# A change to a kernel

A Trainium2 kernel in raw Bass. Each change is traced through the code before it is run; then its result is given, and at the end why.

## The inputs

From the reference program:

~~~python
kernel_name = 'mk_xattn_seq_d1_seqx_r4_c5e457'
~~~

The reference program's inputs, by name, type and shape:

~~~text
x: float32 [4, 512, 512]
ctx_2048: float32 [4, 64, 512]
mask_Bx1xSxS2_ff0: float32 [4, 1, 512, 64]
L0_xattn_Wq: float32 [512, 512]
L0_xattn_bq: float32 [512]
L0_xattn_Wk: float32 [512, 128]
L0_xattn_bk: float32 [128]
L0_xattn_Wv: float32 [512, 128]
L0_xattn_bv: float32 [128]
L0_xattn_Wo: float32 [512, 512]
L0_xattn_bo: float32 [512]
L0_xattn_gamma: float32 [512]
L0_xattn_beta: float32 [512]
~~~

## The kernel

This version passes the check below. Parts that the changes do not touch are left out, as marked.

~~~python
from contextlib import ExitStack
import numpy as np
import concourse.bass as bass
from concourse import mybir
ALU = mybir.AluOpType
ACT = mybir.ActivationFunctionType
AX = mybir.AxisListType
F32 = mybir.dt.float32
F32R = mybir.dt.float32r
BF16 = mybir.dt.bfloat16
P = 128
B, L, S, D = 4, 512, 64, 512
NH, KVH = 32, 8
HD = D // NH
NC = D // P
HPC = NH // NC
KPC = KVH // NC
PAIRS = HPC // 2
GRP = NH // KVH
BLK = 32
NB = L // BLK
EPS = 1e-6
SCALE = 0.25
# ... lines 24 to 42 stand in the diff
            return ctx.enter_context(nc.sbuf_tensor(name, shape, dt))
        def sem(name):
            return ctx.enter_context(nc.semaphore(name))
        const = sb("const", [P, C_ALL])
# ... lines 47 to 58 left out
        wo_hi = sb("wo_hi", [P, NC, D], F32R)
        wo_lo = sb("wo_lo", [P, NC, D], F32R)
        xt_raw = sb("xt_raw", [P, NC, L])
# ... lines 62 to 66 left out
        k_rep = sb("k_rep", [P, B, 2, KVH, S])
        k_blk = sb("k_blk", [P, 2, KVH, GRP, S], F32R)
        v_rows = sb("v_rows", [P, B, P])
        v_blk = sb("v_blk", [P, KVH, 2, HD])
        mask_raw = sb("mask_raw", [P, L])
# ... lines 72 to 90 stand in the diff
        y = sb("y", [P, NC, D])
        stats = sb("stats", [P, NC, 6])
# ... lines 93 to 97 left out
        ps_s = ctx.enter_context(nc.psum_tensor("ps_s", [P, PAIRS, L], F32))
        ps_o = ctx.enter_context(nc.psum_tensor("ps_o", [P, L], F32))
        ps_z = ctx.enter_context(nc.psum_tensor("ps_z", [P, L], F32))
        ps_w = ctx.enter_context(nc.psum_tensor("ps_w", [P, 2, L], F32))
# ... lines 102 to 106 left out
        x_in = [sem(f"x_in{k}") for k in range(NC)]
        mask_in = sem("mask_in")
# ... lines 109 to 123 left out
        x_lo_ready = sem("x_lo_ready")
        k_ready = sem("k_ready")
        v_ready = sem("v_ready")
        mask_rounded = sem("mask_rounded")
        mask_ready = sem("mask_ready")
# ... lines 129 to 137 stand in the diff
        shifted = sem("shifted")
        exp_done = sem("exp_done")
        pv_done = sem("pv_done")
        o_copied = sem("o_copied")
        z_read = sem("z_read")
# ... lines 143 to 148 stand in the diff
        o_hi_ready = sem("o_hi_ready")
        o_lo_ready = sem("o_lo_ready")
        res_ready = sem("res_ready")
        resid_done = sem("resid_done")
        stats_done = sem("stats_done")
# ... lines 154 to 164 left out
        def _(sp):
# ... lines 166 to 171 left out
            for h in range(2):
                sp.dma_start(mask_raw[h * S:(h + 1) * S, :], mask_t[0]).then_inc(mask_in, 16)
            sp.dma_start(bo_sb[:], row(bo).broadcast_to([P, D])).then_inc(vec_in, 16)
            sp.dma_start(gamma_sb[:], row(gamma).broadcast_to([P, D])).then_inc(vec_in, 16)
            sp.dma_start(beta_sb[:], row(beta).broadcast_to([P, D])).then_inc(vec_in, 16)
            for t in range(NC):
                sp.dma_start(res_x[:, t, :], wo[t * P:(t + 1) * P, :]).then_inc(res_in[t], 16)
# ... lines 179 to 206 stand in the diff
                sp.wait_ge(y_dma[t], 16 * (B + 1))
        @block.tensor
# ... lines 209 to 222 stand in the diff
                    wl = wq_lo[:, k, c * P:(c + 1) * P]
                    mm(dst, wh, x_hi[:, k, :], start=k == 0, stop=False)
                    mm(dst, wh, x_lo[:, k, :], start=False, stop=False)
                    last = mm(dst, wl, x_hi[:, k, :], start=False, stop=k == NC - 1)
                last.then_inc(item_done, 1)
            def spread_item(bt, c, bank, free=None):
                pe.wait_ge(rsum_ready, bt + 1)
                if free:
                    pe.wait_ge(*free)
# ... lines 232 to 247 stand in the diff
                pe.wait_ge(q_read, i + 1)
                pe.wait_ge(k_ready, i + 1)
                if c == 0:
                    pe.wait_ge(mask_ready, b + 1)
                for j in range(PAIRS):
# ... lines 253 to 255 left out
                    q = q_parts[:, c % 2, j // 2, :]
                    mm(ps_s[:, j, :], k_blk[:, 0, kv, g:g + 2, :], q, start=True, stop=False, skip_group_check=True)
                    mm(ps_s[:, j, :], k_blk[:, 1, kv, g:g + 2, :], q, start=False, stop=False, skip_group_check=True)
                    last = mm(ps_s[:, j, :], const_r[:, C_MASK:C_MASK + P], mask_parts[:],
                              start=False, stop=True, skip_group_check=True)
# ... lines 261 to 272 stand in the diff
                if not (isinstance(i, int) and i == 0):
                    pe.wait_ge(o_copied, i)
                if c == 0:
                    pe.wait_ge(v_ready, b + 1)
                    if not isinstance(b, int) or b > 0:
                        pe.wait_ge(z_read, b)
                for j in range(PAIRS):
                    mm(ps_o[BLK * j:BLK * (j + 1), :], v_blk[:, KPC * c + j // 2, :, :], probs[:, c % 2, j, :],
                       start=True, stop=True)
                for j in range(PAIRS):
                    last = mm(ps_z[BLK * j:BLK * (j + 1), :], const[:, C_SUM + c * BLK:C_SUM + (c + 1) * BLK],
                              probs[:, c % 2, j, :], start=c == 0, stop=c == NC - 1, skip_group_check=True)
                last.then_inc(pv_done, 1)
            pe.wait_ge(k_in, 4 * 16)
            for k in range(NC):
                last = mm(ps_o[:, 0:B * S], wk_sb[:, k, :], ctx_sb[:, k, :], start=k == 0, stop=k == NC - 1)
            last.then_inc(kt_done, 1)
            pe.wait_ge(v_in, 16)
            for b in range(B):
                for k in range(NC):
                    for h in range(2):
                        last = mm(ps_z[h * S:(h + 1) * S, b * P:(b + 1) * P], ctx_sb[:, k, b * S:(b + 1) * S],
# ... lines 295 to 297 left out
            for part, parts in enumerate((kt_hi, kt_lo)):
                pe.wait_ge(kt_split, part + 1)
                if part:
                    pe.wait_ge(rep_copied_a, 1)
                    pe.wait_ge(rep_copied_d, 1)
                for kv in range(KVH):
                    last = mm(ps_s[:, kv // 2, (kv % 2) * B * S:(kv % 2 + 1) * B * S],
# ... lines 305 to 361 stand in the diff
            for k in range(NC):
                act.dma_start(y[:, k, :], wq[k * P:(k + 1) * P, :]).then_inc(y_dma[k], 16)
            act.dma_start(wv_sb[:], wv.rearrange("(k p) n -> p k n", p=P)).then_inc(v_in, 16)
            act.dma_start(bv_sb[:], row(bv).broadcast_to([P, P])).then_inc(vec_in, 16)
            go = nc.scalar.activation
            def x_high(b, k):
                act.wait_ge(x_in[k], 16 * (b + 1))
                go(x_hi[:, k, :], xt_raw[:, k, :], ACT.Copy).then_inc(x_hi_ready, 1)
            def mask_round(b):
# ... lines 371 to 388 stand in the diff
                    go(probs[:, c % 2, 2 * g:2 * g + 2, :], ps_s[:, 2 * g:2 * g + 2, :], ACT.Exp).then_inc(exp_done, 1)
# ... lines 390 to 413 stand in the diff
                go(k_rep[:, :, part, 0:4, :].rearrange("p b h s -> p h b s"),
                   ps_s[:, 0:2, :].rearrange("p k (e b s) -> p (k e) b s", e=2, b=B), ACT.Copy).then_inc(rep_copied_a, 1)
            for k in range(NC):
# ... lines 417 to 470 stand in the diff
                scale(B - 1, t)
# ... lines 472 to 528 stand in the diff
            def mean_of(t):
                v.bn_aggr(mean_var[:, t, :], stats[:, t, :]).then_inc(mean_done, 1)
            def times_gamma(bt, t):
# ... lines 532 to 550 stand in the diff
            v.tensor_copy(kt_hi[:], kt[:]).then_inc(kt_split, 1)
            dve.wait_ge(kt_split, 1)
            v.tensor_tensor(kt_lo[:], kt[:], kt_hi[:].bitcast(F32), ALU.subtract).then_inc(kt_split, 1)
            for part in range(2):
                dve.wait_ge(rep_done, part + 1)
                v.tensor_copy(k_rep[:, :, part, 4:8, :].rearrange("p b h s -> p h b s"),
                              ps_s[:, 2:4, :].rearrange("p k (e b s) -> p (k e) b s", e=2, b=B)).then_inc(rep_copied_d, 1)
            for k in range(NC):
# ... lines 559 to 561 left out
                v.tensor_tensor(wq_lo[:, k, :], y[:, k, :], wq_hi[:, k, :].bitcast(F32), ALU.subtract).then_inc(wq_lo_ready, 1)
                dve.wait_ge(x_hi_ready, k + 1)
                v.tensor_tensor(x_lo[:, k, :], xt_raw[:, k, :], x_hi[:, k, :].bitcast(F32), ALU.subtract).then_inc(x_lo_ready, 1)
            dve.wait_ge(v_done, 1)
            dve.wait_ge(vec_in, 5 * 16)
            v.tensor_tensor(v_rows[:], ps_z[:].rearrange("p (b n) -> p b n", b=B),
# ... lines 568 to 608 stand in the diff
            def k_blocks(b, c):
                kv = slice(KPC * c, KPC * (c + 1))
                head = const[:, C_HEAD:C_HEAD + GRP].rearrange("p (o g r) -> p o g r", o=1, r=1).broadcast_to([P, KPC, GRP, S])
                for part in range(2):
                    src = k_rep[:, b, part, kv, :] if isinstance(b, int) else \
                        k_rep[:, bass.ds(b, 1), part, kv, :].rearrange("p o h s -> p (o h) s")
                    last = gp.tensor_tensor(k_blk[:, part, kv, :, :],
                                            src.rearrange("p h (o s) -> p h o s", o=1).broadcast_to([P, KPC, GRP, S]),
                                            head, ALU.mult)
                last.then_inc(k_ready, 1)
            def v_blocks(b):
                src = v_rows[:, b, :] if isinstance(b, int) else v_rows[:, bass.ds(b, 1), :].rearrange("p o n -> p (o n)")
                half = const[:, C_HALF:C_HALF + 2].rearrange("p (o h r) -> p o h r", o=1, r=1).broadcast_to([P, KVH, 2, HD])
                gp.tensor_tensor(v_blk[:], src.rearrange("p (k o d) -> p k o d", k=KVH, o=1).broadcast_to([P, KVH, 2, HD]),
                                 half, ALU.mult).then_inc(v_ready, 1)
            def x_low(b, k):
                pool.wait_ge(x_hi_ready, 4 * b + k + 1)
# ... lines 626 to 632 stand in the diff
            def inv_std(bt, t):
                m = 4 * bt + t + 1
                pool.wait_ge(mean_done, m)
                gp.tensor_tensor(var_eps[:, t:t + 1], mean_var[:, t, 1:2], eps[:], ALU.add).then_inc(eps_done, 1)
                pool.wait_ge(eps_done, m)
                gp.tensor_tensor(rstd[:, t:t + 1], var_eps[:, t:t + 1], neg_half[:], ALU.pow).then_inc(rstd_done, 1)
            def add_beta(bt, t):
                pool.wait_ge(scaled, 4 * bt + t + 1)
                gp.tensor_tensor(y[:, t, :], y[:, t, :], beta_sb[:], ALU.add).then_inc(y_ready, 1)
# ... lines 642 to 648 left out
            for c in range(NC):
                k_blocks(0, c)
            pool.wait_ge(v_copied, 1)
# ... lines 652 to 713 stand in the diff
    for part in range(2):
        for h in range(2):
            c[part * S + np.arange(S), C_MASK + h * S + np.arange(S)] = 1
# ... lines 717 to 759 left out
~~~

## The check

Each version is built for the chip and then run in the instruction-level simulator with its race detector on. The run must end, and the outputs must be finite and agree with the reference within bounds. A version can fail by a data race, a semaphore race, a deadlock, NaN or inf, wrong values, a read of memory that it has not written, or a refusal by the build. The simulator fills memory that was never written with NaN and refuses most reads of bytes that still belong to an earlier tile.

## Change 1, to the kernel above

~~~diff
--- before.py
+++ after.py
@@ -24,19 +24,27 @@
 C_MASK, C_SPREAD = 0, P
 C_ROUNDED = C_SPREAD + NC * P
 C_ID, C_MAX = C_ROUNDED, C_ROUNDED + P
-C_SUM = C_MAX + 2 * P
+C_SUM = C_MAX + PAIRS * P
 C_HEAD = C_SUM + NC * BLK
 C_HALF = C_HEAD + GRP
 C_ALL = C_HALF + 2
-ITEMS = ["Q1", "Q2", "R0", "R1", "R2", "R3", "Q3", "O0", "O1", "O2", "O3", "Q0"]
-def item(b, name, tail, last=False):
-    if last:
-        return 12 * B - 8 + ["R0", "R1", "R2", "R3", "O0", "O1", "O2", "O3"].index(name)
-    if not tail:
-        return ["Q1", "Q2", "Q3", "Q0"].index(name) + 1
-    return 12 * b - 7 + ITEMS.index(name)
-def bank_of(name, tail, last=False):
-    return item(1, name, tail, last) % 2
+ITEMS = {
+    "lead": ["Q0", "Q1", "Q2"],
+    "first": ["Q3", "Q0", "Q1", "Q2", "R0", "R1", "R2", "R3"],
+    "loop": ["Q3", "O0", "Q0", "O1", "Q1", "O2", "Q2", "O3", "R0", "R1", "R2", "R3"],
+    "last": ["Q3", "O0", "O1", "O2", "O3", "R0", "R1", "R2", "R3"],
+}
+BEFORE = len(ITEMS["lead"]) + len(ITEMS["first"])
+PER_LOOP = len(ITEMS["loop"])
+def item(b, name, part):
+    at = ITEMS[part].index(name)
+    if part == "lead":
+        return at
+    if part == "first":
+        return len(ITEMS["lead"]) + at
+    return PER_LOOP * b - PER_LOOP + BEFORE + at
+def bank_of(name, part):
+    return item(1, name, part) % 2
 def cross_attention(nc, x_t, x_n, ctx_t, mask_t, wq, bq, wk, bk, wv, bv, wo, bo, gamma, beta, consts, out):
     with ExitStack() as ctx:
         def sb(name, shape, dt=F32):
@@ -72,19 +80,18 @@
         mask_rnd = sb("mask_rnd", [P, L], F32R)
         mask_parts = sb("mask_parts", [P, L], F32R)
         q_parts = sb("q_parts", [P, 2, 2, L], F32R)
-        blk_max = sb("blk_max", [P, 2, 2 * NB])
-        oth_max = sb("oth_max", [P, 2, 2 * NB])
-        tok_max = sb("tok_max", [P, 2, 2 * NB])
-        max_rest = sb("max_rest", [P, 2, 2 * NB])
-        max_cols = sb("max_cols", [P, 2, NB, BLK], BF16)
-        max_rows = sb("max_rows", [P, 2, L], BF16)
-        neg_pick = sb("neg_pick", [P, 2 * P], BF16)
+        blk_max = sb("blk_max", [P, PAIRS, NB])
+        oth_max = sb("oth_max", [P, PAIRS, NB])
+        tok_max = sb("tok_max", [P, PAIRS, NB])
+        max_rest = sb("max_rest", [P, PAIRS, NB])
+        max_cols = sb("max_cols", [P, NB, BLK], BF16)
+        max_rows = sb("max_rows", [P, L], BF16)
+        neg_pick = sb("neg_pick", [P, PAIRS * P], BF16)
         probs = sb("probs", [P, 2, PAIRS, L])
-        o_raw = sb("o_raw", [P, NC, L])
+        o_sb = sb("o_sb", [P, NC, L])
         rsum = sb("rsum", [P, L])
         rsum_hi = sb("rsum_hi", [P, L], F32R)
         rsum_lo = sb("rsum_lo", [P, L], F32R)
-        o_norm = sb("o_norm", [P, 2, L])
         o_hi = sb("o_hi", [P, NC, L], F32R)
         o_lo = sb("o_lo", [P, NC, L], F32R)
         res_x = sb("res_x", [P, NC, D])
@@ -129,9 +136,7 @@
         scores_done = sem("scores_done")
         max_done = sem("max_done")
         oth_copied = sem("oth_copied")
-        tok_max_done = sem("tok_max_done")
         max_top_done = sem("max_top_done")
-        max_rest_done = sem("max_rest_done")
         max_mid_done = sem("max_mid_done")
         max_low_done = sem("max_low_done")
         max_ready = sem("max_ready")
@@ -143,6 +148,7 @@
         rsum_hi_done = sem("rsum_hi_done")
         rsum_ready = sem("rsum_ready")
         item_done = sem("item_done")
+        last_out_done = sem("last_out_done")
         q_read = sem("q_read")
         q_hi_done = sem("q_hi_done")
         norm_done = sem("norm_done")
@@ -179,28 +185,30 @@
             def store(bt, t):
                 sp.wait_ge(y_ready, 4 * bt + t + 1)
                 sp.dma_start(out[bass.ds((bt * NC + t) * P, P), :], y[:, t, :]).then_inc(y_dma[t], 16)
-            def batch(b, tail, nxt):
-                if nxt:
-                    sp.wait_ge(x_lo_ready, 4 * b + 4)
-                    for k in range(NC):
-                        sp.dma_start(xt_raw[:, k, :], x_t[b + 1, k] if isinstance(b, int) else
-                                     x_t[bass.ds(b + 1, 1), k].rearrange("o p n -> (o p) n")).then_inc(x_in[k], 16)
-                    sp.wait_ge(mask_ready, b + 1)
-                    for h in range(2):
-                        sp.dma_start(mask_raw[h * S:(h + 1) * S, :], mask_t[b + 1] if isinstance(b, int) else
-                                     mask_t[bass.ds(b + 1, 1)].rearrange("o p n -> (o p) n")).then_inc(mask_in, 16)
+            def load_next(b):
+                sp.wait_ge(x_lo_ready, 4 * b + 4)
+                for k in range(NC):
+                    sp.dma_start(xt_raw[:, k, :], x_t[b + 1, k] if isinstance(b, int) else
+                                 x_t[bass.ds(b + 1, 1), k].rearrange("o p n -> (o p) n")).then_inc(x_in[k], 16)
+                sp.wait_ge(mask_ready, b + 1)
+                for h in range(2):
+                    sp.dma_start(mask_raw[h * S:(h + 1) * S, :], mask_t[b + 1] if isinstance(b, int) else
+                                 mask_t[bass.ds(b + 1, 1)].rearrange("o p n -> (o p) n")).then_inc(mask_in, 16)
+            def tails(b, part):
                 for t in range(NC):
-                    if tail:
+                    if part != "first":
                         sp.wait_ge(resid_done, 4 * b - 4 + t + 1)
                     else:
                         sp.wait_ge(wo_lo_ready, t + 1)
                     sp.dma_start(res_x[:, t, :], x_n[bass.ds((b * NC + t) * P, P), :]).then_inc(res_in[t], 16)
-                    if tail:
+                    if part != "first":
                         store(b - 1, t)
-            batch(0, tail=False, nxt=True)
+            load_next(0)
+            tails(0, "first")
             with sp.Fori(1, B - 1) as b:
-                batch(b, tail=True, nxt=True)
-            batch(B - 1, tail=True, nxt=False)
+                load_next(b)
+                tails(b, "loop")
+            tails(B - 1, "last")
             for t in range(NC):
                 store(B - 1, t)
             for t in range(NC):
@@ -209,14 +217,12 @@
         def _(pe):
             mm = nc.tensor.matmul
             def q_item(b, c, bank, free=None):
-                if c == 0 and not isinstance(b, int):
-                    pe.wait_ge(x_lo_ready, 4 * b + 4)
                 dst = ps_w[:, bank, :]
                 if free:
                     pe.wait_ge(*free)
                 for k in range(NC):
-                    if c == 0 and isinstance(b, int):
-                        if b == 0:
+                    if c == 0:
+                        if isinstance(b, int) and b == 0:
                             pe.wait_ge(wq_lo_ready, k + 1)
                         pe.wait_ge(x_lo_ready, 4 * b + k + 1)
                     wh = wq_hi[:, k, c * P:(c + 1) * P]
@@ -232,16 +238,18 @@
                 sel = const_r[:, C_SPREAD + c * P:C_SPREAD + (c + 1) * P]
                 mm(ps_w[:, bank, :], sel, rsum_hi[:], start=True, stop=False)
                 mm(ps_w[:, bank, :], sel, rsum_lo[:], start=False, stop=True).then_inc(item_done, 1)
+            def out_products(dst, c, t):
+                oh = o_hi[:, c, t * P:(t + 1) * P]
+                ol = o_lo[:, c, t * P:(t + 1) * P]
+                mm(dst, oh, wo_hi[:, c, :], start=c == 0, stop=False, skip_group_check=True)
+                mm(dst, oh, wo_lo[:, c, :], start=False, stop=False, skip_group_check=True)
+                return mm(dst, ol, wo_hi[:, c, :], start=False, stop=c == NC - 1, skip_group_check=True)
             def out_item(bt, t, bank, free=None):
                 if free:
                     pe.wait_ge(*free)
                 pe.wait_ge(o_lo_ready, 4 * bt + 4)
                 for c in range(NC):
-                    oh = o_hi[:, c, t * P:(t + 1) * P]
-                    ol = o_lo[:, c, t * P:(t + 1) * P]
-                    mm(ps_w[:, bank, :], oh, wo_hi[:, c, :], start=c == 0, stop=False)
-                    mm(ps_w[:, bank, :], oh, wo_lo[:, c, :], start=False, stop=False)
-                    last = mm(ps_w[:, bank, :], ol, wo_hi[:, c, :], start=False, stop=c == NC - 1)
+                    last = out_products(ps_w[:, bank, :], c, t)
                 last.then_inc(item_done, 1)
             def scores(b, c):
                 i = 4 * b + c
@@ -261,12 +269,12 @@
                     if j % 2 == 1:
                         last.then_inc(scores_done, 1)
             def shift(b, c):
-                for g in range(2):
-                    pe.wait_ge(max_ready, 2 * (4 * b + c) + g + 1)
-                    for j in range(2):
-                        last = mm(ps_s[:, 2 * g + j, :], neg_pick[:, j * P:(j + 1) * P],
-                                  max_rows[:, g, :], start=False, stop=True, skip_group_check=True)
-                    last.then_inc(shifted, 1)
+                pe.wait_ge(max_ready, 4 * b + c + 1)
+                for j in range(PAIRS):
+                    last = mm(ps_s[:, j, :], neg_pick[:, j * P:(j + 1) * P], max_rows[:],
+                              start=False, stop=True, skip_group_check=True)
+                    if j % 2 == 1:
+                        last.then_inc(shifted, 1)
             def values(b, c):
                 i = 4 * b + c
                 pe.wait_ge(exp_done, 2 * i + 2)
@@ -305,57 +313,73 @@
                               pick[:, kv * P:(kv + 1) * P], parts[:],
                               start=True, stop=True)
                 last.then_inc(rep_done, 1)
-            q_item(0, 0, 0)
+            q_item(0, 0, bank_of("Q0", "lead"))
             pe.wait_ge(rep_copied_a, 2)
             pe.wait_ge(rep_copied_d, 2)
-            def batch(b, tail, nxt):
-                def bank(name):
-                    return bank_of(name, tail)
-                bt = b - 1
-                scores(b, 0)
-                q_item(b, 1, bank("Q1"))
-                shift(b, 0)
-                if tail:
-                    values(bt, NC - 1)
-                scores(b, 1)
-                q_item(b, 2, bank("Q2"))
-                if tail:
-                    spread_item(bt, 0, bank("R0"))
-                shift(b, 1)
-                values(b, 0)
-                if tail:
-                    spread_item(bt, 1, bank("R1"), (q_read, 4 * b + 3))
-                    spread_item(bt, 2, bank("R2"), (norm_done, 4 * bt + 1))
-                    spread_item(bt, 3, bank("R3"), (norm_done, 4 * bt + 2))
+            def pair_of_steps(b, part):
+                tail = part == "loop"
+                scores(b + 1, 0)
+                q_item(b + 1, 1, bank_of("Q1", part))
+                if tail:
+                    out_item(b - 1, 2, bank_of("O2", part), (resid_done, 4 * b - 2))
+                shift(b + 1, 0)
+                if part != "lead":
+                    values(b, 3)
+                scores(b + 1, 1)
+                q_item(b + 1, 2, bank_of("Q2", part))
+                if tail:
+                    out_item(b - 1, 3, bank_of("O3", part), (resid_done, 4 * b - 1))
+                shift(b + 1, 1)
+                if part == "loop":
+                    spread_item(b, 0, bank_of("R0", part), (q_read, 4 * b + 7))
+                    spread_item(b, 1, bank_of("R1", part), (resid_done, 4 * b))
+                elif part == "first":
+                    spread_item(b, 0, bank_of("R0", part))
+                    spread_item(b, 1, bank_of("R1", part), (q_read, 4 * b + 7))
+                values(b + 1, 0)
+                if part != "lead":
+                    spread_item(b, 2, bank_of("R2", part), (norm_done, 4 * b + 1))
+                    spread_item(b, 3, bank_of("R3", part), (norm_done, 4 * b + 2))
+            def iteration(b, part):
+                tail = part != "first"
                 scores(b, 2)
-                q_item(b, 3, bank("Q3"), (norm_done, 4 * bt + 3) if tail else None)
-                if tail:
-                    out_item(bt, 0, bank("O0"))
+                q_item(b, 3, bank_of("Q3", part), (norm_done, 4 * b - 1) if tail else None)
+                if tail:
+                    out_item(b - 1, 0, bank_of("O0", part))
                 shift(b, 2)
                 values(b, 1)
-                if tail:
-                    out_item(bt, 1, bank("O1"), (q_read, 4 * b + 4))
                 scores(b, 3)
-                if tail:
-                    out_item(bt, 2, bank("O2"), (resid_done, 4 * bt + 1))
+                if part != "last":
+                    q_item(b + 1, 0, bank_of("Q0", part))
+                if tail:
+                    out_item(b - 1, 1, bank_of("O1", part), (resid_done, 4 * b - 3) if part == "loop" else None)
+                if part == "last":
+                    out_item(b - 1, 2, bank_of("O2", part), (resid_done, 4 * b - 3))
                 shift(b, 3)
                 values(b, 2)
-                if tail:
-                    out_item(bt, 3, bank("O3"), (resid_done, 4 * bt + 2))
-                if nxt:
-                    q_item(b + 1, 0, bank("Q0"), (resid_done, 4 * bt + 3) if tail else None)
-            batch(0, tail=False, nxt=True)
+                if part == "last":
+                    out_item(b - 1, 3, bank_of("O3", part), (resid_done, 4 * b - 2))
+                else:
+                    pair_of_steps(b, part)
+            pair_of_steps(-1, "lead")
+            iteration(0, "first")
             pe.wait_ge(wo_lo_ready, NC)
             with pe.Fori(1, B - 1) as b:
-                batch(b, tail=True, nxt=True)
-            batch(B - 1, tail=True, nxt=False)
-            bt = B - 1
-            values(bt, NC - 1)
+                iteration(b, "loop")
+            iteration(B - 1, "last")
+            b = B - 1
+            values(b, 3)
             for c in range(NC):
-                spread_item(bt, c, bank_of(f"R{c}", True, True),
-                            (resid_done, 4 * bt - 1 + c) if c < 2 else (norm_done, 4 * bt - 1 + c))
-            for t in range(NC):
-                out_item(bt, t, bank_of(f"O{t}", True, True), (resid_done, 4 * bt - 1 + t) if t >= 2 else None)
+                spread_item(b, c, bank_of(f"R{c}", "last"),
+                            (resid_done, 4 * b - 1 + c) if c < 2 else (norm_done, 4 * b - 1 + c))
+            pe.wait_ge(exp_done, 8 * B)
+            for c, tiles in ((0, range(NC)), (1, range(NC)), *(((2, 3), (t,)) for t in range(NC))):
+                for k in (c,) if isinstance(c, int) else c:
+                    pe.wait_ge(o_lo_ready, 4 * b + k + 1)
+                    for t in tiles:
+                        last = out_products(ps_s[:, t, :], k, t)
+                if not isinstance(c, int):
+                    last.then_inc(last_out_done, 1)
         @block.scalar
         def _(act):
             act.dma_start(wk_sb[:], wk.rearrange("(k p) n -> p k n", p=P)).then_inc(k_in, 16)
@@ -371,18 +395,12 @@
                 act.wait_ge(mask_in, 32 * (b + 1))
                 go(mask_parts[0:S, :], mask_raw[0:S, :], ACT.Copy)
                 go(mask_rnd[S:P, :], mask_raw[S:P, :], ACT.Copy).then_inc(mask_rounded, 1)
-            def q_high(b, c, n):
+            def q_high(b, c, n, bank):
                 act.wait_ge(item_done, n + 1)
                 for h in range(2):
                     r = slice(h * 64, h * 64 + 64)
-                    go(q_parts[r, c % 2, h, :], ps_w[r, q_bank[c], :], ACT.Identity,
+                    go(q_parts[r, c % 2, h, :], ps_w[r, bank, :], ACT.Identity,
                        bias=bq_sb[r, c:c + 1]).then_inc(q_hi_done, 1)
-            def other_blocks(b, c):
-                for g in range(2):
-                    act.wait_ge(max_done, 2 * (4 * b + c) + g + 1)
-                    for h in range(2):
-                        last = go(oth_max[64 * h:64 * h + 32, g, :], blk_max[64 * h + 32:64 * h + 64, g, :], ACT.Copy)
-                    last.then_inc(oth_copied, 1)
             def exps(b, c):
                 for g in range(2):
                     act.wait_ge(shifted, 2 * (4 * b + c) + g + 1)
@@ -390,24 +408,20 @@
             def copy_out(b, c, again):
                 act.wait_ge(pv_done, 4 * b + c + 1)
                 if again:
-                    act.wait_ge(norm_done, 4 * b - 4 + c + 1)
-                go(o_raw[:, c, :], ps_o[:], ACT.Copy).then_inc(o_copied, 1)
+                    act.wait_ge(o_lo_ready, 4 * b - 4 + c + 1)
+                go(o_sb[:, c, :], ps_o[:], ACT.Copy).then_inc(o_copied, 1)
             def o_high(bt, c):
                 act.wait_ge(norm_done, 4 * bt + c + 1)
-                go(o_hi[:, c, :], o_norm[:, c % 2, :], ACT.Copy).then_inc(o_hi_ready, 1)
+                go(o_hi[:, c, :], o_sb[:, c, :], ACT.Copy).then_inc(o_hi_ready, 1)
             def scale(bt, t):
                 act.wait_ge(gamma_done, 4 * bt + t + 1)
                 act.wait_ge(rstd_done, 4 * bt + t + 1)
                 go(y[:, t, :], y[:, t, :], ACT.Copy, scale=rstd[:, t:t + 1]).then_inc(scaled, 1)
-            q_bank = {}
-            def banks(tail):
-                q_bank.update({1: bank_of("Q1", tail), 2: bank_of("Q2", tail), 3: bank_of("Q3", tail),
-                               0: bank_of("Q0", tail)})
             act.wait_ge(k_in, 4 * 16)
             go(pick.rearrange("p (h o d) -> p h o d", h=KVH, d=HD),
                const[:, C_ID:C_ID + P].rearrange("p (h o d) -> p h o d", h=KVH, o=1).broadcast_to([P, KVH, P // HD, HD]),
                ACT.Copy)
-            go(neg_pick[:], const[:, C_MAX:C_MAX + 2 * P], ACT.Copy)
+            go(neg_pick[:], const[:, C_MAX:C_MAX + PAIRS * P], ACT.Copy)
             go(const_r[:], const[:, 0:C_ROUNDED], ACT.Copy).then_inc(const_rounded, 1)
             for part in range(2):
                 act.wait_ge(rep_done, part + 1)
@@ -417,54 +431,59 @@
                 x_high(0, k)
             mask_round(0)
             act.wait_ge(vec_in, 5 * 16)
-            q_bank[0] = 0
-            q_high(0, 0, 0)
-            def batch(b, tail, nxt):
-                banks(tail)
-                other_blocks(b, 0)
-                q_high(b, 1, item(b, "Q1", tail))
-                exps(b, 0)
-                if tail:
-                    copy_out(b - 1, NC - 1, again=False)
-                other_blocks(b, 1)
-                q_high(b, 2, item(b, "Q2", tail))
-                exps(b, 1)
-                if not tail:
+            q_high(0, 0, item(0, "Q0", "lead"), bank_of("Q0", "lead"))
+            def pair_of_steps(b, part):
+                tail = part == "loop"
+                q_high(b + 1, 1, item(b, "Q1", part), bank_of("Q1", part))
+                exps(b + 1, 0)
+                if part != "lead":
+                    copy_out(b, 3, again=tail)
+                if tail:
+                    scale(b - 1, 1)
+                q_high(b + 1, 2, item(b, "Q2", part), bank_of("Q2", part))
+                if tail:
+                    scale(b - 1, 2)
+                exps(b + 1, 1)
+                if part != "lead":
+                    o_high(b, 0)
+                    o_high(b, 1)
+                copy_out(b + 1, 0, again=part != "lead")
+                if part != "lead":
+                    o_high(b, 2)
+                    o_high(b, 3)
+                if tail:
+                    scale(b - 1, 3)
+            def iteration(b, part):
+                tail = part != "first"
+                q_high(b, 3, item(b, "Q3", part), bank_of("Q3", part))
+                if part != "last":
+                    x_high(b + 1, 0)
+                    x_high(b + 1, 1)
+                exps(b, 2)
+                copy_out(b, 1, again=tail)
+                if part != "last":
+                    x_high(b + 1, 2)
+                    x_high(b + 1, 3)
+                    q_high(b + 1, 0, item(b, "Q0", part), bank_of("Q0", part))
+                    mask_round(b + 1)
+                exps(b, 3)
+                copy_out(b, 2, again=tail)
+                if tail:
+                    scale(b - 1, 0)
+                if part == "first":
                     for k in range(NC):
                         act.wait_ge(res_in[k], 16)
                         go(wo_hi[:, k, :], res_x[:, k, :], ACT.Copy).then_inc(wo_hi_ready, 1)
-                if tail:
-                    o_high(b - 1, 0)
-                copy_out(b, 0, again=tail)
-                if tail:
-                    for c in range(1, NC):
-                        o_high(b - 1, c)
-                other_blocks(b, 2)
-                q_high(b, 3, item(b, "Q3", tail))
-                exps(b, 2)
-                copy_out(b, 1, again=tail)
-                if nxt:
-                    for k in range(NC):
-                        x_high(b + 1, k)
-                if tail:
-                    scale(b - 1, 0)
-                other_blocks(b, 3)
-                if tail:
-                    scale(b - 1, 1)
-                exps(b, 3)
-                copy_out(b, 2, again=tail)
-                if nxt:
-                    mask_round(b + 1)
-                if nxt:
-                    q_high(b + 1, 0, item(b, "Q0", tail))
-                if tail:
-                    scale(b - 1, 2)
-                    scale(b - 1, 3)
-            batch(0, tail=False, nxt=True)
+                if part != "last":
+                    pair_of_steps(b, part)
+            pair_of_steps(-1, "lead")
+            iteration(0, "first")
             with act.Fori(1, B - 1) as b:
-                batch(b, tail=True, nxt=True)
-            batch(B - 1, tail=True, nxt=False)
-            copy_out(B - 1, NC - 1, again=False)
+                iteration(b, "loop")
+            iteration(B - 1, "last")
+            for t in range(1, NC):
+                scale(B - 2, t)
+            copy_out(B - 1, 3, again=True)
             for c in range(NC):
                 o_high(B - 1, c)
             for t in range(NC):
@@ -472,57 +491,77 @@
         @block.vector
         def _(dve):
             v = nc.vector
-            def q_low(b, c, n, bank):
+            def q_low(b, c, bank):
                 for h in range(2):
                     r, o = slice(h * 64, h * 64 + 64), slice(64 - h * 64, 128 - h * 64)
                     dve.wait_ge(q_hi_done, 2 * (4 * b + c) + h + 1)
                     last = v.scalar_tensor_tensor(q_parts[o, c % 2, h, :], ps_w[r, bank, :], bq_sb[r, c:c + 1],
                                                   q_parts[r, c % 2, h, :].bitcast(F32), ALU.add, ALU.subtract)
                 last.then_inc(q_read, 1)
-            def maxima(b, c):
+            def maxima(b, c, tile=None):
+                i = 4 * b + c
+                cols = max_cols[:, :, 0:3 * PAIRS].rearrange("p n (j e) -> p j n e", e=3)
                 for g in range(2):
-                    G = 2 * (4 * b + c) + g
-                    cols = max_cols[:, g, :, 0:6].rearrange("p n (j e) -> p j n e", e=3)
-                    tok = tok_max[:, g, :].rearrange("p (j n) -> p j n", j=2)
-                    rest = max_rest[:, g, :].rearrange("p (j n) -> p j n", j=2)
-                    dve.wait_ge(scores_done, G + 1)
-                    v.tensor_reduce(blk_max[:, g, :], ps_s[:, 2 * g:2 * g + 2, :].rearrange(
-                        "p j (n r) -> p (j n) r", r=BLK), AX.X, ALU.max, apply_transpose=True).then_inc(max_done, 1)
-                    dve.wait_ge(max_done, G + 1)
-                    dve.wait_ge(oth_copied, G + 1)
-                    v.tensor_tensor(tok_max[:, g, :], blk_max[:, g, :], oth_max[:, g, :], ALU.max).then_inc(tok_max_done, 1)
-                    dve.wait_ge(tok_max_done, G + 1)
-                    v.tensor_copy(cols[:, :, :, 0], tok).then_inc(max_top_done, 1)
-                    dve.wait_ge(max_top_done, G + 1)
-                    v.tensor_tensor(rest, tok, cols[:, :, :, 0], ALU.subtract).then_inc(max_rest_done, 1)
-                    dve.wait_ge(max_rest_done, G + 1)
-                    v.tensor_copy(cols[:, :, :, 1], rest).then_inc(max_mid_done, 1)
-                    dve.wait_ge(max_mid_done, G + 1)
-                    v.tensor_tensor(cols[:, :, :, 2], rest, cols[:, :, :, 1], ALU.subtract).then_inc(max_low_done, 1)
-                    dve.wait_ge(max_low_done, G + 1)
-                    v.transpose(max_rows[:, g, :], max_cols[:, g, :, :].rearrange("p n e -> p (n e)")).then_inc(max_ready, 1)
+                    dve.wait_ge(scores_done, 2 * i + g + 1)
+                    if tile and g == 0:
+                        dve.wait_ge(stats_done, 4 * tile[0] + tile[1] + 1)
+                    v.tensor_reduce(blk_max[:, 2 * g:2 * g + 2, :], ps_s[:, 2 * g:2 * g + 2, :].rearrange(
+                        "p j (n r) -> p j n r", r=BLK), AX.X, ALU.max, apply_transpose=True).then_inc(max_done, 1)
+                    if tile and g == 0:
+                        mean_of(tile[1])
+                dve.wait_ge(max_done, 2 * i + 2)
+                for h in range(2):
+                    last = v.tensor_copy(oth_max[64 * h:64 * h + 32, :, :], blk_max[64 * h + 32:64 * h + 64, :, :])
+                last.then_inc(oth_copied, 1)
+                dve.wait_ge(oth_copied, i + 1)
+                v.tensor_tensor(tok_max[:], blk_max[:], oth_max[:], ALU.max)
+                v.tensor_tensor(cols[:, :, :, 0], blk_max[:], oth_max[:], ALU.max).then_inc(max_top_done, 1)
+                dve.wait_ge(max_top_done, i + 1)
+                v.tensor_tensor(max_rest[:], tok_max[:], cols[:, :, :, 0], ALU.subtract)
+                v.tensor_tensor(cols[:, :, :, 1], tok_max[:], cols[:, :, :, 0], ALU.subtract).then_inc(max_mid_done, 1)
+                dve.wait_ge(max_mid_done, i + 1)
+                v.tensor_tensor(cols[:, :, :, 2], max_rest[:], cols[:, :, :, 1], ALU.subtract).then_inc(max_low_done, 1)
+                dve.wait_ge(max_low_done, i + 1)
+                v.transpose(max_rows[:], max_cols[:].rearrange("p n e -> p (n e)")).then_inc(max_ready, 1)
             def mask_low(b):
                 dve.wait_ge(mask_rounded, b + 1)
                 v.tensor_tensor(mask_parts[S:P, :], mask_raw[S:P, :], mask_rnd[S:P, :].bitcast(F32),
                                 ALU.subtract).then_inc(mask_ready, 1)
-            def reciprocals(b):
+            def reciprocals(b, tile=None):
                 dve.wait_ge(pv_done, 4 * b + 4)
+                if tile:
+                    dve.wait_ge(stats_done, 4 * tile[0] + tile[1] + 1)
                 v.reciprocal(rsum[:], ps_z[:]).then_inc(z_read, 1)
+                if tile:
+                    mean_of(tile[1])
+            def split_reciprocals(b):
                 dve.wait_ge(z_read, b + 1)
                 v.tensor_copy(rsum_hi[:], rsum[:]).then_inc(rsum_hi_done, 1)
                 dve.wait_ge(rsum_hi_done, b + 1)
                 v.tensor_tensor(rsum_lo[:], rsum[:], rsum_hi[:].bitcast(F32), ALU.subtract).then_inc(rsum_ready, 1)
-            def normalise(bt, c, n, bank):
-                dve.wait_ge(item_done, n + 1)
-                dve.wait_ge(o_copied, 4 * bt + c + 1)
-                if c >= 2:
-                    dve.wait_ge(o_lo_ready, 4 * bt + c - 1)
-                v.tensor_tensor(o_norm[:, c % 2, :], ps_w[:, bank, :], o_raw[:, c, :], ALU.mult).then_inc(norm_done, 1)
-            def residual(bt, t, n, bank):
-                dve.wait_ge(item_done, n + 1)
+            def normalise(b, c, part, tile=None):
+                dve.wait_ge(item_done, item(b, f"R{c}", part) + 1)
+                dve.wait_ge(o_copied, 4 * b + c + 1)
+                if tile:
+                    dve.wait_ge(stats_done, 4 * tile[0] + tile[1] + 1)
+                v.tensor_tensor(o_sb[:, c, :], ps_w[:, bank_of(f"R{c}", part), :], o_sb[:, c, :],
+                                ALU.mult).then_inc(norm_done, 1)
+                if tile:
+                    mean_of(tile[1])
+            def residual(bt, t, part, tile=None):
+                if part == "end":
+                    dve.wait_ge(last_out_done, t + 1)
+                    proj = ps_s[:, t, :]
+                else:
+                    dve.wait_ge(item_done, item(bt + 1, f"O{t}", part) + 1)
+                    proj = ps_w[:, bank_of(f"O{t}", part), :]
                 dve.wait_ge(res_ready, 4 * bt + t + 1)
                 dve.wait_ge(y_dma[t], 16 * (bt + 1))
-                v.tensor_tensor(y[:, t, :], ps_w[:, bank, :], res_x[:, t, :], ALU.add).then_inc(resid_done, 1)
+                if tile:
+                    dve.wait_ge(stats_done, 4 * tile[0] + tile[1] + 1)
+                v.tensor_tensor(y[:, t, :], proj, res_x[:, t, :], ALU.add).then_inc(resid_done, 1)
+                if tile:
+                    mean_of(tile[1])
             def statistics(bt, t):
                 dve.wait_ge(resid_done, 4 * bt + t + 1)
                 v.bn_stats(stats[:, t, :], y[:, t, :]).then_inc(stats_done, 1)
@@ -532,19 +571,6 @@
                 dve.wait_ge(mean_done, 4 * bt + t + 1)
                 v.scalar_tensor_tensor(y[:, t, :], y[:, t, :], mean_var[:, t, 0:1], gamma_sb[:],
                                        ALU.subtract, ALU.mult).then_inc(gamma_done, 1)
-            def norm_pair(bt, t, n0, n1, between=None):
-                residual(bt, t, *n0)
-                statistics(bt, t)
-                dve.wait_ge(stats_done, 4 * bt + t + 1)
-                residual(bt, t + 1, *n1)
-                mean_of(t)
-                statistics(bt, t + 1)
-                if between:
-                    between()
-                dve.wait_ge(stats_done, 4 * bt + t + 2)
-                times_gamma(bt, t)
-                mean_of(t + 1)
-                times_gamma(bt, t + 1)
             dve.wait_ge(kt_done, 1)
             v.tensor_scalar(kt[:], ps_o[:, 0:B * S], bk_sb[:], SCALE, ALU.add, ALU.mult).then_inc(kt_added, 1)
             dve.wait_ge(kt_added, 1)
@@ -568,41 +594,76 @@
                             bv_sb[:].rearrange("p (o n) -> p o n", o=1).broadcast_to([P, B, P]), ALU.add).then_inc(v_copied, 1)
             dve.wait_ge(zeroed, 2)
             mask_low(0)
-            q_low(0, 0, 0, 0)
-            def batch(b, tail, nxt):
-                def n(name):
-                    return item(b, name, tail), bank_of(name, tail)
-                maxima(b, 0)
-                q_low(b, 1, *n("Q1"))
-                if tail:
-                    reciprocals(b - 1)
-                maxima(b, 1)
-                q_low(b, 2, *n("Q2"))
-                if tail:
-                    for c in range(NC):
-                        normalise(b - 1, c, *n(f"R{c}"))
+            q_low(0, 0, bank_of("Q0", "lead"))
+            def pair_of_steps(b, part):
+                tail = part == "loop"
+                maxima(b + 1, 0, (b - 1, 1) if tail else None)
+                q_low(b + 1, 1, bank_of("Q1", part))
+                if tail:
+                    times_gamma(b - 1, 1)
+                    residual(b - 1, 2, part)
+                    statistics(b - 1, 2)
+                if part != "lead":
+                    reciprocals(b, (b - 1, 2) if tail else None)
+                maxima(b + 1, 1)
+                if part != "lead":
+                    split_reciprocals(b)
+                q_low(b + 1, 2, bank_of("Q2", part))
+                if tail:
+                    residual(b - 1, 3, part)
+                    times_gamma(b - 1, 2)
+                    statistics(b - 1, 3)
+                if part != "lead":
+                    normalise(b, 0, part, (b - 1, 3) if tail else None)
+                    normalise(b, 1, part)
+                    if tail:
+                        times_gamma(b - 1, 3)
+                    normalise(b, 2, part)
+                    normalise(b, 3, part)
+            def iteration(b, part):
+                tail = part != "first"
                 maxima(b, 2)
-                q_low(b, 3, *n("Q3"))
-                if tail:
-                    norm_pair(b - 1, 0, n("O0"), n("O1"))
-                maxima(b, 3)
-                if nxt:
+                q_low(b, 3, bank_of("Q3", part))
+                if tail:
+                    residual(b - 1, 0, part)
+                    statistics(b - 1, 0)
+                maxima(b, 3, (b - 1, 0) if tail else None)
+                if part != "last":
                     mask_low(b + 1)
-                if tail and nxt:
-                    norm_pair(b - 1, 2, n("O2"), n("O3"), between=lambda: q_low(b + 1, 0, *n("Q0")))
-                elif tail:
-                    norm_pair(b - 1, 2, n("O2"), n("O3"))
-                else:
-                    q_low(b + 1, 0, *n("Q0"))
-            batch(0, tail=False, nxt=True)
+                    q_low(b + 1, 0, bank_of("Q0", part))
+                if tail:
+                    times_gamma(b - 1, 0)
+                    residual(b - 1, 1, part)
+                    statistics(b - 1, 1)
+                if part != "last":
+                    pair_of_steps(b, part)
+            pair_of_steps(-1, "lead")
+            iteration(0, "first")
             with dve.Fori(1, B - 1) as b:
-                batch(b, tail=True, nxt=True)
-            batch(B - 1, tail=True, nxt=False)
-            reciprocals(B - 1)
-            for c in range(NC):
-                normalise(B - 1, c, item(B, f"R{c}", True, True), bank_of(f"R{c}", True, True))
-            for t in (0, 2):
-                norm_pair(B - 1, t, *((item(B, f"O{u}", True, True), bank_of(f"O{u}", True, True)) for u in (t, t + 1)))
+                iteration(b, "loop")
+            iteration(B - 1, "last")
+            b = B - 1
+            residual(b - 1, 2, "last", (b - 1, 1))
+            statistics(b - 1, 2)
+            residual(b - 1, 3, "last", (b - 1, 2))
+            times_gamma(b - 1, 1)
+            reciprocals(b)
+            statistics(b - 1, 3)
+            split_reciprocals(b)
+            times_gamma(b - 1, 2)
+            normalise(b, 0, "last", (b - 1, 3))
+            normalise(b, 1, "last")
+            normalise(b, 2, "last")
+            normalise(b, 3, "last")
+            times_gamma(b - 1, 3)
+            for t in range(NC):
+                residual(b, t, "end", (b, t - 1) if t else None)
+                statistics(b, t)
+                if t:
+                    times_gamma(b, t - 1)
+            dve.wait_ge(stats_done, 4 * b + 4)
+            mean_of(3)
+            times_gamma(b, 3)
         @block.gpsimd
         def _(pool):
             gp = nc.gpsimd
@@ -626,7 +687,7 @@
                 gp.tensor_tensor(x_lo[:, k, :], xt_raw[:, k, :], x_hi[:, k, :].bitcast(F32), ALU.subtract).then_inc(x_lo_ready, 1)
             def o_low(bt, c):
                 pool.wait_ge(o_hi_ready, 4 * bt + c + 1)
-                gp.tensor_tensor(o_lo[:, c, :], o_norm[:, c % 2, :], o_hi[:, c, :].bitcast(F32), ALU.subtract).then_inc(o_lo_ready, 1)
+                gp.tensor_tensor(o_lo[:, c, :], o_sb[:, c, :], o_hi[:, c, :].bitcast(F32), ALU.subtract).then_inc(o_lo_ready, 1)
             def add_bo(bt, t):
                 pool.wait_ge(res_in[t], 16 * (bt + 2))
                 gp.tensor_tensor(res_x[:, t, :], res_x[:, t, :], bo_sb[:], ALU.add).then_inc(res_ready, 1)
@@ -652,62 +713,74 @@
             pool.wait_ge(zeroed, 4)
             v_blocks(0)
             pool.wait_ge(vec_in, 5 * 16)
-            def batch(b, tail, nxt):
-                def blocks(c):
-                    pool.wait_ge(scores_done, 2 * (4 * b + c) + 2)
-                    k_blocks(b + 1, c)
-                if nxt:
-                    blocks(0)
-                if tail:
-                    for t in range(NC):
-                        add_bo(b - 1, t)
-                    pool.wait_ge(pv_done, 4 * b)
-                    v_blocks(b)
-                if nxt:
-                    blocks(1)
-                if tail:
-                    for c in range(NC):
-                        o_low(b - 1, c)
+            def blocks(b, c):
+                pool.wait_ge(scores_done, 8 * b + 2 * c + 2)
+                k_blocks(b + 1, c)
+            def pair_of_steps(b, part):
+                tail = part == "loop"
+                blocks(b, 2)
+                if tail:
+                    inv_std(b - 1, 1)
+                    add_beta(b - 1, 1)
+                pool.wait_ge(pv_done, 4 * b + 4)
+                v_blocks(b + 1)
+                if tail:
+                    inv_std(b - 1, 2)
+                blocks(b, 3)
+                if tail:
+                    add_beta(b - 1, 2)
+                for c in range(NC):
+                    o_low(b, c)
+                if tail:
+                    inv_std(b - 1, 3)
+                    add_beta(b - 1, 3)
+            def iteration(b, part):
+                tail = part != "first"
+                if part != "last":
+                    blocks(b, 0)
+                if tail:
+                    add_bo(b - 1, 0)
+                    add_bo(b - 1, 1)
+                if part != "last":
+                    for k in range(NC):
+                        x_low(b + 1, k)
+                    blocks(b, 1)
+                if tail:
+                    add_bo(b - 1, 2)
+                    add_bo(b - 1, 3)
+                    inv_std(b - 1, 0)
+                    add_beta(b - 1, 0)
                 else:
                     for k in range(NC):
                         pool.wait_ge(wo_hi_ready, k + 1)
                         gp.tensor_tensor(wo_lo[:, k, :], res_x[:, k, :], wo_hi[:, k, :].bitcast(F32),
                                          ALU.subtract).then_inc(wo_lo_ready, 1)
-                if nxt:
-                    blocks(2)
-                    for k in range(NC):
-                        x_low(b + 1, k)
-                if tail:
-                    inv_std(b - 1, 0)
-                    inv_std(b - 1, 1)
-                if nxt:
-                    blocks(3)
-                if tail:
-                    add_beta(b - 1, 0)
-                    add_beta(b - 1, 1)
-                    inv_std(b - 1, 2)
-                if tail:
-                    add_beta(b - 1, 2)
-                    inv_std(b - 1, 3)
-                    add_beta(b - 1, 3)
-            batch(0, tail=False, nxt=True)
+                if part != "last":
+                    pair_of_steps(b, part)
+            iteration(0, "first")
             with pool.Fori(1, B - 1) as b:
-                batch(b, tail=True, nxt=True)
-            batch(B - 1, tail=True, nxt=False)
+                iteration(b, "loop")
+            iteration(B - 1, "last")
+            b = B - 1
+            for t in (1, 2):
+                inv_std(b - 1, t)
+                add_beta(b - 1, t)
             for t in range(NC):
-                add_bo(B - 1, t)
+                add_bo(b, t)
+            inv_std(b - 1, 3)
             for c in range(NC):
-                o_low(B - 1, c)
+                o_low(b, c)
+            add_beta(b - 1, 3)
             for t in range(NC):
-                inv_std(B - 1, t)
+                inv_std(b, t)
                 if t:
-                    add_beta(B - 1, t - 1)
-            add_beta(B - 1, NC - 1)
+                    add_beta(b, t - 1)
+            add_beta(b, NC - 1)
 def constants():
     c = np.zeros((P, C_ALL), np.float32)
     r = np.arange(P)
     c[r, C_ID + r] = 1
-    for j in range(2):
+    for j in range(PAIRS):
         for h in range(2):
             for part in range(3):
                 c[64 * h + 3 * j + part, C_MAX + j * P + 64 * h:C_MAX + j * P + 64 * (h + 1)] = -1
~~~

### Trace

1. Hunks in order.
- Constants: `C_MAX` widened to PAIRS*P; `item`/`bank_of` renumbered into lead, first, loop and last.
- Buffers: maxima tiles hold four pairs; `o_raw` and `o_norm` merge into `o_sb`; `last_out_done` is new, `tok_max_done` and `max_rest_done` go.
- SP: `load_next` and `tails`.
- PE: waits in `q_item`, `out_products`, `shift`, a new item order, and last products into `ps_s`.
- ACT: `other_blocks` gone, `copy_out` guarded by `o_lo_ready`, new order and epilogue.
- DVE: `maxima` over both groups, `tile` hooks, in-place `normalise`, new epilogue.
- Pool: `blocks`, `o_low` and its order. Constants loop over PAIRS.

2. Item numbers. Lead gives Q0,Q1,Q2 = 0,1,2; first gives Q3..R3 = 3..10; loop b=1 gives 11..22, b=2 gives 23..34; last gives 35..43. PE emits in the same order in each part. PER_LOOP is 12, even, so parity at b=1 is parity at every b: loop Q3 bank 1, O0 bank 0; last R0 bank 0, R1 bank 1. Numbers and banks agree.

3. Is each `ps_w` bank read before its rewrite? First: R1 (8, bank 0) follows Q2 (6) and waits q_read 7. Loop b=1: Q3 (11) follows R2 (9), norm_done 3; O0 (12) follows R3, closed by o_lo_ready 4; O1 waits resid_done 1, O2 2, O3 3; R0 (19) waits q_read 11; R1 waits resid_done 4. Last: O2 waits resid_done 9, O3 10, R0 11, R1 12, R2 norm_done 13, R3 14. Every value names the reader of item n-2.

4. Maxima. Does the four-pair packing fit? Columns 0:12 of each 32 block become rows 64h+3j+part, at most 64h+11, and `constants` writes -1 at exactly those rows for j in 0..3. `tok_max` has no increment of its own, yet its reader waits max_top_done from the next VectorE instruction on the same FIFO queue. `max_rows` is rewritten after scores_done of step i, and PE issues those scores after shift(i-1); matmuls complete in order, as the Trainium skill's TensorE page states. The cross-quadrant copy into `oth_max` has one SBUF input, so the two-input quadrant hazard does not arise.

5. Can `o_sb` in place lose data? `copy_out(b,c)` on a second use waits o_lo_ready 4b-4+c+1; `o_low` follows `o_high`, which follows `normalise`. All three users are finished. First uses at b=0 pass again=False, including copy_out(0,3). Closed.

6. Masks and x. `mask_round(b+1)` follows `q_high(b+1,0)`, whose item Q0 is issued after scores(b,3), the last reader of the old `mask_parts`. `x_high(b+1,0)` follows item Q3, the last reader of the old `x_hi`. `probs` slot c%2: values(i-2) precedes shift(i) on PE, and exps(i) waits for that shift. Closed.

7. Last products into `ps_s`: exp_done 8*B = 32 means all exps are done. Bank t starts its group at k=0 and has one group, so no other `start` clears its bits. last_out_done t+1 gates residual(3,t). Closed.

8. Waits round the loop, b=1. ACT order in the pair: q_high(2,1), exps(2,0), copy_out(1,3), scale(0,1), q_high(2,2), scale(0,2), exps(2,1), o_high(1,0), o_high(1,1), copy_out(2,0), o_high(1,2), o_high(1,3), scale(0,3). scale(0,3) needs gamma_done 4. DVE issues times_gamma(0,3) after normalise(1,1), which needs o_copied 6, already given. Pool's inv_std(0,3) follows o_low(1,3), whose o_high is already past. The loop advances.

9. SP at the end: tails(3) loads t=3 only after store(2,2), needing y_ready 11. Pool issues add_beta(2,1) and add_beta(2,2) before the four add_bo(3,t). No cycle there.

10. ACT at the end. After iteration(3,"last") the count of copy_out is (0,0)..(3,2), so o_copied = 15. The next lines are `for t in range(1, NC): scale(B - 2, t)` and only then `copy_out(B - 1, 3, again=True)`. Does every one of those scales get its input without the 16th copy?
- scale(2,1) needs gamma_done 10: DVE gives it after residual(2,3). Fine.
- scale(2,2) needs gamma_done 11: DVE gives it after reciprocals(3), pv_done 16; values(3,3) waits o_copied 15 and exp_done 32. Fine.
- scale(2,3) needs gamma_done 12, from times_gamma(2,3).

11. DVE at the end: `normalise(b, 0..3, "last")` stand before `times_gamma(b - 1, 3)`. normalise(3,3) runs `dve.wait_ge(o_copied, 4 * b + c + 1)` = 16. The only increment of `o_copied` is in `copy_out`, and the 16th is copy_out(3,3). ACT holds it behind scale(2,3), which waits gamma_done 12. Its only source is times_gamma(2,3), behind normalise(3,3) on DVE. Before it gamma_done counts (0,0)..(2,2) = 11. Each engine waits for the other.

12. Could something else release it? rstd_done 12 comes from Pool's inv_std(2,3), which is not blocked, but gamma_done has no other producer. In the loop the matching copy_out(b,3) came first in the pair, so no earlier trip shows this cycle. It does not depend on timing.

13. Weighing: banks, buffers and counts close through all iterations; the epilogue has a certain cycle of ACT at gamma_done 12 and DVE at o_copied 16. A small residual doubt is the four-dimensional `apply_transpose` operand, which the Trainium skill does not say is refused. The forecast is a deadlock after the last iteration.

Verdict before the run: it deadlocks (chance of passing: 3 in 100).

### Result

The version deadlocked.

~~~text
DeadlockException: Deadlock detected!
simulate(): machine quiescent with 54 timeline(s) still parked — deadlock:
  core 0 I-1074: parked on SemWait { wait: SyncWait { sync_type: semaphore, id: 156, ant_name: Some("o_lo_ready"), wait_mode: sem_ge_imm, wait_value: Some(13), wait_reg: None }, receive_overhead_ns: 29 }
  core 0 I-1092: parked on Devi
~~~

## Trying a fix

Steps 10 and 11 found this fault. I-1074, parked on o_lo_ready 13, matches PE's last products at `4 * b + k + 1`, b=3, k=0: o_low(3,0) needs o_high(3,0), queued behind the blocked copy_out(3,3). The second parked entry is cut.

~~~diff
--- before.py
+++ after.py
@@ -654,7 +654,7 @@
             normalise(b, 0, "last", (b - 1, 3))
             normalise(b, 1, "last")
+            times_gamma(b - 1, 3)
             normalise(b, 2, "last")
             normalise(b, 3, "last")
-            times_gamma(b - 1, 3)
             for t in range(NC):
                 residual(b, t, "end", (b, t - 1) if t else None)
~~~

`times_gamma(b - 1, 3)` now follows `normalise(b, 1, "last")`, as in the loop. Its mean_done 12 comes from normalise(3,0), and neither earlier normalise needs o_copied above 14. So gamma_done reaches 12, scale(2,3) runs, and copy_out(3,3) supplies o_copied 16. No count or buffer changes, and y[:, 3, :] is untouched by the normalises. The remaining risk is a race or wrong value in the final residuals or products, which the deadlock would have hidden; their printed waits close. Chance of passing: 90 in 100.

The patched version passed the check.

The run confirms that moving `times_gamma(b - 1, 3)` ahead of the last two normalises cures the fault; every wait stays, and the patched version was not run on a chip. It gives up no part of the change, only the start of `normalise(b, 2, "last")` and `normalise(b, 3, "last")` ahead of that product. By the code, ACT's `copy_out(B - 1, 3, again=True)` before the `scale(B - 2, t)` loop would also serve; no run shown tested that.

## Why change 1 failed

The rule comes from the code: each engine issues its waits in order, and `gamma_done` and `o_copied` each have one producing engine. Before the change, the last `batch` gave all of DVE's `times_gamma` and ACT's `scale` calls of batch 2 ahead of DVE's final normalises and ACT's final copy. A chip would likely hang as well (not run), as the Trainium skill's page on debugging hangs lists unsatisfiable semaphore waits.

The trace in hindsight. The forecast of the trace was right, and steps 10 to 12 decided it. Step 7 covers the last products without naming their wait for `o_lo_ready`, which is held downstream of the cycle. The doubt in step 13 about the `apply_transpose` operand is settled as far as the check goes: the patched version, with the same operand, was built, ran to the end and agreed with the reference.

To carry over. When a software pipeline is reordered, trace the peeled epilogue separately: follow each wait to the increment that meets it, through as many engines as it takes, and check that no such chain comes back to an increment queued behind the first wait, even where the loop body has them in a safe order.
